# A change to a kernel

A Trainium2 kernel in raw Bass. Each change is traced through the code before it is run; then its result is given, and at the end why.

## The inputs

The reference program's inputs, by name, type and shape:

~~~text
x: float32 [4, 128, 128, 128]
L0_conv_ln0_g: float32 [128]
L0_conv_ln0_b: float32 [128]
L0_conv_ln1_g: float32 [128]
L0_conv_ln1_b: float32 [128]
L0_conv_ln2_g: float32 [128]
L0_conv_ln2_b: float32 [128]
L0_conv_W_out: float32 [128, 128]
L0_conv_W_whiten: float32 [128, 128]
L0_conv_W_key: float32 [512, 128]
L0_conv_W_recep: float32 [128, 128]
L0_conv_W_value: float32 [128, 512]
L0_ffn_W: float32 [128, 128]
L0_ffn_V: float32 [128, 128]
L0_ffn_gamma: float32 [128]
L0_ffn_beta: float32 [128]
~~~

## The kernel

This version passes the check below. Parts that the changes do not touch are left out, as marked.

~~~python
import concourse.bass as bass
from concourse import mybir
from contextlib import ExitStack
def metaformer_kernel(nc, x, ln0_g, ln0_b, ln1_g, ln1_b, ln2_g, ln2_b,
                      W_out, W_whiten, W_key, W_recep, W_value,
                      W_ffn, V_ffn, bn_gamma, bn_beta, out):
    f32, f32r, i32 = mybir.dt.float32, mybir.dt.float32r, mybir.dt.int32
    ALU, ACT, AX = mybir.AluOpType, mybir.ActivationFunctionType, mybir.AxisListType
    B, C, H, Wd = x.shape
    T = H * Wd
    N = 512
    NT = B * T // N
    TPB = T // N
    HB = W_key.shape[0] // C
    L = 16
    CPT = N // L
    NC = T // L
    BLK = N // C
    WARM = 14
    TOL = 2.0 ** -21
    G = 4
    GC = NC // G
    GT = TPB // G
    SPLIT = 1
    STAGE = 2
    STAGES = TPB // STAGE
    RING = 10
    EARLY = 8
    LN_EPS = 1e-5
    KAPPA = (1.0 + LN_EPS) ** -0.5
    EPS0 = LN_EPS * 1e-6 / (1.0 + LN_EPS)
    x_d = x.rearrange("b c h w -> b c (h w)")
    out_d = out.rearrange("b c h w -> b c (h w)")
    xp_d = nc.dram_tensor("x_prime", (C, NT * N), f32, kind="Internal").ap()
    wx_d = nc.dram_tensor("w_x", (C, NT * N), f32, kind="Internal").ap()
    ctx = ExitStack()
    with ctx:
        def sb(name, cols, dt=f32, rows=C):
            return ctx.enter_context(nc.sbuf_tensor(name, [rows, cols], dt))
        def sem(name):
            return ctx.enter_context(nc.semaphore(name))
        def sems(name, n):
            return [sem(f"{name}{i}") for i in range(n)]
# ... lines 44 to 53 left out
        rec_hi, rec_lo = sb("rec_hi", C, f32r), sb("rec_lo", C, f32r)
        wf_T = sb("wf_T", C)
        value_hi, value_lo = sb("value_hi", SPLIT * C, f32r), sb("value_lo", SPLIT * C, f32r)
        value_T = sb("value_T", (HB - SPLIT) * C)
# ... lines 58 to 65 left out
        def tile(n=1):
            at = arena_at[0]
            arena_at[0] += n
            return [arena[:, (at + k) * N:(at + k + 1) * N] for k in range(n)]
        x_in = tile(4)
        (xn,), (xg,), (u,) = (tile() for _ in range(3))
        t0, t1 = tile(2), tile(2)
        (sg,), (y1,), (gate,), (y2,) = (tile() for _ in range(4))
        xt = tile(4)
        relu = tile(HB)
        hid = tile(HB)
        recep = tile(2)
        (rkv,) = tile()
        xp = tile(2)
        (wn,) = tile()
        wx = tile(2)
        assert arena_at[0] <= TPB + (RING - EARLY) * STAGE
        last_xp, last_y = wx_buf[(B - 2) % 2], wx_buf[(B - 1) % 2]
        LNS = ("0", "1", "2", "e")
# ... lines 85 to 87 left out
        rs = {k: sb(f"rs{k}", BLK) for k in LNS}
        shift0 = sb("shift0", BLK)
        bn_parts = sb("bn_parts", NT * 6)
        bn_mv = sb("bn_mv", 2)
        bn_small = sb("bn_small", 3)
        bn_scale = sb("bn_scale", 1)
        bn_bias = sb("bn_bias", 1)
        zero_warm_y = [sb(f"warm_y{k}", 1 + NC) for k in range(2)]
        warm_y, first_y = [z[:, 1:1 + NC] for z in zero_warm_y], [z[:, 0:NC] for z in zero_warm_y]
        pre = sb("pre", NC)
        diff = ln0_rows
        agree = sb("agree", B)
        agree_all = sb("agree_all", 1)
        agree_f = sb("agree_f", 1, rows=1)
        agree_i = sb("agree_i", 1, i32, rows=1)
        banks = [ctx.enter_context(nc.psum_tensor(f"bank{k}", [C, N], f32)) for k in range(8)]
        p_x, p_u, p_xp, p_wx, p_ha, p_hb, p_y2, p_kv = banks
        p_hid = (p_hb, p_ha, p_y2, p_hb)
        rows_in, weights_in, pool_prep, dve_prep, pe_prep = (sem(n) for n in ("rows_in", "weights_in", "pool_prep", "dve_prep", "pe_prep"))
        x_loaded = sems("x_loaded", 4)
        xp_stored = sems("xp_stored", 2)
        wx_stored = sems("wx_stored", 2)
        var_ok = {k: sem(f"var{k}_ok") for k in LNS}
        mv_part = {k: sem(f"mv{k}_part") for k in LNS}
        aggr_turn = sem("aggr_turn")
        shift0_ok, u_ok, y2_ok, wn_ok, y2_lo_ok, rkv_ok, t1_ok, xt_ok, bn_ok = (
            sem(n) for n in ("shift0_ok", "u_ok", "y2_ok", "wn_ok", "y2_lo_ok", "rkv_ok", "t1_ok", "xt_ok", "bn_ok"))
        rs_ok = {k: sem(f"rs{k}_ok") for k in LNS}
        hid_lo_ok = sems("hid_lo_ok", SPLIT)
        xg_ok, t0_ok, gate_ok, xp_ok = (sem(n) for n in ("xg_ok", "t0_ok", "gate_ok", "xp_ok"))
        hid_hi_ok, hid_ok, sg_ok, y1_ok, xn_ok, y2_hi_ok, recep_ok, relu_ok, wx_ok = (
            sem(n) for n in ("hid_hi_ok", "hid_ok", "sg_ok", "y1_ok", "xn_ok", "y2_hi_ok", "recep_ok", "relu_ok", "wx_ok"))
        x_tr, t1_tr, xp_tr, u_tr, y2_tr, wn_tr = (
            sem(n) for n in ("x_tr", "t1_tr", "xp_tr", "u_tr", "y2_tr", "wn_tr"))
        att_mm, rec_mm, hid_mm, kva_mm, kv_mm, wx_mm = (
            sem(n) for n in ("att_mm", "rec_mm", "hid_mm", "kva_mm", "kv_mm", "wx_mm"))
        bn_dve, bn_pool, bn_ready = sem("bn_dve"), sem("bn_pool"), sem("bn_ready")
        wx_back = sems("wx_back", 2)
# ... lines 126 to 134 left out
        PREP_DMAS = 6 + 7
        LAG = 7
        FIRST = LAG + 3
        LOOP_END = (NT - FIRST) // 8 * 8
        def phase1(eng, step):
            for i in range(1, FIRST):
                step(0, i)
            with eng.Fori(0, LOOP_END - 7, 8) as base:
                for m in range(FIRST, FIRST + 8):
                    step(base, m)
            for i in range(FIRST + LOOP_END, NT + LAG):
                step(0, i)
        def live(base, n):
            return not isinstance(base, int) or 0 <= base + n < NT
        def wait(eng, s, count):
            if not isinstance(count, int) or count > 0:
                eng.wait_ge(s, count)
        def ring(base, m, size, each=16):
            return base * (each // size) + each * (m // size + 1)
        seq_wx = wx_even[:, 0:B * N].rearrange("c (b n) -> c b n", b=B)
# ... lines 155 to 157 left out
        def blocks(ap):
            return ap.rearrange("p (j c) -> p j c", c=C)
        def by_block(buf):
            return buf[:, :].rearrange("p (j k) -> p j k", j=BLK)
        def per_token(ap):
            return ap.unsqueeze(2).to_broadcast([C, BLK, C])
        def by_step(buf):
            return buf.rearrange("p (t s c) -> p t s c", s=L, c=CPT)
        def group_of(buf, g, s):
            return by_step(buf)[:, g * GT:(g + 1) * GT, bass.ds(s, 1), :].rearrange("p t s c -> p (t s) c")
        def wx_in(b):
            return 16 * ((TPB, 1)[b % 2] + STAGES * (b // 2))
        def stage(k):
            at = TPB + (k + RING - EARLY) % RING * STAGE
            return arena[:, at * N:(at + STAGE) * N]
        def by_dve(t):
            return t % 4 != 3
        def add_last(eng, t, done):
            at = last_xp[:, t * N:(t + 1) * N].rearrange("p (c s) -> p c s", s=L)
            eng.tensor_tensor(at, at, last_y[:, t * N:(t + 1) * N].rearrange("p (s c) -> p c s", c=CPT), ALU.add)\
               .then_inc(done, 1)
        def hidden_rest(eng, j, base, n):
            wait(eng, hid_ok, 4 * (base + n) + j + 1)
            wait(eng, hid_hi_ok, SPLIT * (base + n) + j + 1)
            wait(eng, kva_mm, base + n)
            eng.tensor_tensor(hid_lo[j], hid[j], hid_hi[j].bitcast(f32), ALU.subtract).then_inc(hid_lo_ok[j], 1)
        def cols(ap):
            return ap.rearrange("p (t c) -> p t c", c=CPT)
        block = ctx.enter_context(nc.Block())
        @block.sync
        def _(sp):
            SW = STAGE * N
            def stage_load(k):
                if k >= RING:
                    sp.wait_ge(stage_out[k % RING], 16 * (k // RING))
                sp.dma_start(stage(k), xp_d[:, k * SW:(k + 1) * SW]).then_inc(stage_in[k % RING], 16)
            def load_and_store(b, base, m):
                if live(base, m - 4):
                    wait(sp, xt_ok, base + m - 3)
                if live(base, m):
                    col = (base + m - b * TPB) * N
                    sp.dma_start(x_in[m % 4], x_d[b, :, bass.ds(col, N)]).then_inc(x_loaded[m % 4], 16)
                if live(base, m - 6):
                    wait(sp, xp_ok, base + m - 5)
                    sp.dma_start(xp_d[:, bass.ds((base + m - 6) * N, N)], xp[m % 2]).then_inc(xp_stored[m % 2], 16)
                if live(base, m - 8):
                    wait(sp, wx_ok, base + m - 7)
# ... lines 205 to 217 left out
            for b in range(B):
                if b == 3:
                    for s in xp_stored:
                        sp.wait_ge(s, 16 * TPB // 2)
                    for k in range(EARLY):
# ... lines 223 to 232 left out
            for m in range(NT, NT + 8):
                load_and_store(B - 1, 0, m)
            for s in xp_stored + wx_stored:
                sp.wait_ge(s, 16 * NT // 2)
            sp.wait_ge(bn_ok, NT)
# ... lines 238 to 240 left out
            for b in range(B - 1):
                for j in range(STAGES):
# ... lines 243 to 248 left out
                    if b + 2 < B:
                        sp.dma_start(free, wx_d[:, (b + 2) * T + at:(b + 2) * T + at + SW]).then_inc(wx_back[b % 2], 16)
                    else:
                        sp.dma_start(free, xp_d[:, (b + 1) * T + at:(b + 1) * T + at + SW]).then_inc(last_xp_in, 16)
                    if j >= 2 and j - 2 + RING < STAGES:
# ... lines 254 to 283 left out
        def _(pe):
            def turn(bank, tile):
                for j in range(BLK):
                    mm = pe.transpose(bank[:, j * C:(j + 1) * C], tile[:, j * C:(j + 1) * C], ident[:, :])
                return mm
            def mm3(bank, hi, lo, m_hi, m_lo, start=True, stop=True):
                pe.matmul(bank, lo, m_hi, start=start, stop=False)
                pe.matmul(bank, hi, m_lo, start=False, stop=False)
                return pe.matmul(bank, hi, m_hi, start=False, stop=stop)
            def mm_tokens(bank, tile, weights):
                for j in range(BLK):
                    mm = pe.matmul(bank[:, j * C:(j + 1) * C], tile[:, j * C:(j + 1) * C], weights,
                                   start=True, stop=True)
                return mm
            def step(base, m):
                n0, n1, n2, n3, n4, n5, n6 = (m - k for k in range(7))
                def hidden(j):
                    mm3(p_hid[j][:, :], key_hi[:, j * C:(j + 1) * C], key_lo[:, j * C:(j + 1) * C],
                        y2_hi[:, :], y2_lo[:, :]).then_inc(hid_mm, 1)
                def value(second):
                    for j in range(2 * second, 2 * second + 2):
                        if j < SPLIT:
                            wait(pe, hid_lo_ok[j], base + n4 + 1)
                            mm = mm3(p_kv[:, :], value_hi[:, j * C:(j + 1) * C], value_lo[:, j * C:(j + 1) * C],
                                     hid_hi[j], hid_lo[j], start=(j == 0), stop=False)
                        else:
                            wait(pe, hid_ok, 4 * (base + n4) + j + 1)
                            mm = pe.matmul(p_kv[:, :], value_T[:, (j - SPLIT) * C:(j - SPLIT + 1) * C], hid[j],
                                           start=(j == 0), stop=(j == HB - 1))
                    mm.then_inc(kv_mm if second else kva_mm, 1)
                if live(base, n0):
                    wait(pe, x_loaded[n0 % 4], ring(base, n0, 4))
                    wait(pe, xn_ok, base + n0)
                    turn(p_x, x_in[n0 % 4]).then_inc(x_tr, 1)
                if live(base, n3):
                    wait(pe, y2_ok, base + n3 + 1)
                    wait(pe, relu_ok, 4 * (base + n3) - 1)
                    turn(p_y2, y2).then_inc(y2_tr, 1)
                if live(base, n2):
                    wait(pe, gate_ok, base + n2 + 1)
                    if not live(base, n1):
                        wait(pe, t1_ok, base + n2)
                    mm_tokens(p_u, gate, out_T).then_inc(att_mm, 1)
                if live(base, n4):
                    wait(pe, rkv_ok, base + n4)
                    value(0)
                if live(base, n5):
                    wait(pe, xp_ok, base + n5 + 1)
                    if live(base, n5 - 2):
                        wait(pe, wx_ok, base + n5 - 1)
                    else:
                        wait(pe, mv_part["e"], 2 * (base + n5) - 1)
                    turn(p_xp, xp[n5 % 2]).then_inc(xp_tr, 1)
                if live(base, n4):
                    value(1)
                if live(base, n3):
                    wait(pe, y2_hi_ok, base + n3 + 1)
                    wait(pe, y2_lo_ok, base + n3 + 1)
                    mm3(p_ha[:, :], rec_hi[:, :], rec_lo[:, :], y2_hi[:, :], y2_lo[:, :]).then_inc(rec_mm, 1)
                    wait(pe, relu_ok, 4 * (base + n3))
                    hidden(0)
                if live(base, n1):
                    wait(pe, u_ok, base + n1 + 1)
                    wait(pe, t1_ok, base + n1)
                    turn(p_u, u).then_inc(u_tr, 1)
                if live(base, n2):
                    wait(pe, t1_ok, base + n2 + 1)
                    if live(base, n6):
                        wait(pe, wn_ok, base + n6 + 1)
                    else:
                        wait(pe, xt_ok, base + n2)
                    turn(p_wx, t1[n2 % 2]).then_inc(t1_tr, 1)
                if live(base, n3):
                    wait(pe, recep_ok, base + n3 + 1)
                    hidden(1)
                    hidden(2)
                if live(base, n6):
                    wait(pe, wn_ok, base + n6 + 1)
                    if live(base, n5):
                        wait(pe, mv_part["e"], 2 * (base + n5) + 1)
                    else:
                        wait(pe, wx_ok, base + n6)
                    turn(p_xp, wn).then_inc(wn_tr, 1)
                if live(base, n3):
                    wait(pe, relu_ok, 4 * (base + n3) + 1)
                    hidden(3)
                if live(base, n5):
                    if live(base, n2):
                        wait(pe, xt_ok, base + n2 + 1)
                    mm_tokens(p_wx, xp[n5 % 2], wf_T[:, :]).then_inc(wx_mm, 1)
            pe.wait_ge(pool_prep, 5)
            step(0, 0)
            pe.wait_ge(weights_in, 16 * PREP_DMAS)
            pe.wait_ge(xn_ok, 1)
            for j in range(HB):
                pe.transpose(p_x[:, j * C:(j + 1) * C], hid[0][:, j * C:(j + 1) * C], ident[:, :])
                pe.transpose(p_y2[:, j * C:(j + 1) * C], hid[1][:, j * C:(j + 1) * C], ident[:, :])
                mm = pe.transpose(p_xp[:, j * C:(j + 1) * C], hid[2][:, j * C:(j + 1) * C], ident[:, :])
            mm.then_inc(pe_prep, 1)
            pe.wait_ge(dve_prep, 7)
            pe.matmul(p_u[:, 0:C], center[:, :], ffn_T, start=True, stop=True)
            pe.matmul(p_ha[:, :], hid[3][:, 0:C], sg, start=True, stop=True)
            pe.matmul(p_hb[:, 0:C], hid[3][:, 0:C], rec_T, start=True, stop=True).then_inc(pe_prep, 1)
            pe.wait_ge(dve_prep, 12)
            for j in range(HB):
                pe.matmul(p_kv[:, j:j + 1], y1[:, j * C:(j + 1) * C], b2, start=True, stop=True)
            pe.matmul(p_kv[:, HB:HB + 1], gate[:, 0:C], b2, start=True, stop=True)
            pe.matmul(p_x[:, :], center[:, :], y2, start=True, stop=True)
            pe.matmul(p_y2[:, 0:C], center[:, :], u[:, 0:C], start=True, stop=True).then_inc(pe_prep, 1)
            pe.wait_ge(dve_prep, 17)
            phase1(pe, step)
            def v_y(g, y):
                pe.matmul(banks[g][:, 0:GC], V_T, y, start=True, stop=True).then_inc(z_mm[g], 1)
# ... lines 397 to 424 left out
        def _(dve):
            def sums(k, tile, base, n):
                wait(dve, mv_part[k], 2 * (base + n))
                for j in range(BLK):
                    s_ = dve.bn_stats(st[k][:, 6 * j:6 * j + 6], tile[:, j * C:(j + 1) * C])
                s_.then_inc(mv_part[k], 1)
            def mean_var(k, base, n):
                wait(dve, mv_part[k], 2 * (base + n) + 1)
                wait(dve, var_ok[k], base + n)
                dve.sem_inc(aggr_turn, 1)
                for j in range(BLK):
                    s_ = dve.bn_aggr(mv[k][:, 2 * j:2 * j + 2], st[k][:, 6 * j:6 * j + 6])
                s_.then_inc(mv_part[k], 1)
            def add_eps(k, eps, base, n):
                wait(dve, mv_part[k], 2 * (base + n) + 2)
                wait(dve, rs_ok[k], base + n)
                dve.tensor_scalar(veps[k][:, :], by_block(mv[k])[:, :, 1], eps, None, ALU.add).then_inc(var_ok[k], 1)
            def scale_tokens(dst, k, src):
                return dve.tensor_tensor(blocks(dst), blocks(src), per_token(rs[k][:, :]), ALU.mult)
            def step(base, m):
                n0, n1, n2, n3, n4, n5, n6, n7 = (m - k for k in range(8))
                if live(base, n0):
                    wait(dve, x_tr, base + n0 + 1)
                    sums("0", p_x, base, n0)
                    wait(dve, shift0_ok, base + n0)
                    mean_var("0", base, n0)
                    add_eps("0", EPS0, base, n0)
                if live(base, n2):
                    wait(dve, att_mm, base + n2 + 1)
                    wait(dve, t1_tr, base + n2 - 1)
                    wait(dve, y2_ok, base + n2 - 1)
                    dve.tensor_tensor(t1[n2 % 2], p_u[:, :], t0[n2 % 2], ALU.add).then_inc(t1_ok, 1)
                if live(base, n6):
                    wait(dve, rs_ok["e"], base + n6 + 1)
                    wait(dve, wx_mm, base + n6 + 1)
                    wait(dve, wn_tr, base + n6)
                    scale_tokens(wn, "e", p_wx[:, :]).then_inc(wn_ok, 1)
                if live(base, n0):
                    wait(dve, rs_ok["0"], base + n0 + 1)
                    wait(dve, xn_ok, base + n0)
                    dve.scalar_tensor_tensor(out=shift0[:, :], in0=by_block(mv["0"])[:, :, 0], scalar=-1.0,
                                             in1=rs["0"][:, :], op0=ALU.mult, op1=ALU.mult).then_inc(shift0_ok, 1)
                if live(base, n2):
                    wait(dve, t1_ok, base + n2 + 1)
                    sums("2", t1[n2 % 2], base, n2)
                if live(base, n3):
                    wait(dve, y2_hi_ok, base + n3 + 1)
                    wait(dve, hid_mm, 4 * (base + n3))
                    dve.tensor_tensor(y2_lo[:, :], p_y2[:, :], y2_hi[:, :].bitcast(f32), ALU.subtract)\
                       .then_inc(y2_lo_ok, 1)
                if live(base, n2):
                    mean_var("2", base, n2)
                if live(base, n1):
                    wait(dve, rs_ok["1"], base + n1 + 1)
                    wait(dve, u_tr, base + n1)
                    for j in range(BLK):
                        s_ = dve.tensor_scalar(u[:, j * C:(j + 1) * C], t0[n1 % 2][:, j * C:(j + 1) * C],
                                               mv["1"][:, 2 * j:2 * j + 1], rs["1"][:, j:j + 1],
                                               ALU.subtract, ALU.mult)
                    s_.then_inc(u_ok, 1)
                if live(base, n5):
                    wait(dve, xp_tr, base + n5 + 1)
                    sums("e", p_xp, base, n5)
                if live(base, n4):
                    wait(dve, kv_mm, base + n4 + 1)
                    wait(dve, recep_ok, base + n4 + 1)
                    wait(dve, xp_ok, base + n4)
                    dve.tensor_tensor(rkv, p_kv[:, :], recep[n4 % 2], ALU.mult).then_inc(rkv_ok, 1)
                if live(base, n2):
                    add_eps("2", LN_EPS, base, n2)
                if live(base, n5):
                    mean_var("e", base, n5)
                if live(base, n2):
                    wait(dve, t1_tr, base + n2 + 1)
                    wait(dve, xp_ok, base + n2 - 3)
                    dve.scalar_tensor_tensor(out=xt[n2 % 4], in0=p_wx[:, :], scalar=2.0, in1=x_in[n2 % 4],
                                             op0=ALU.mult, op1=ALU.add).then_inc(xt_ok, 1)
                if live(base, n0):
                    wait(dve, t0_ok, base + n0 + 1)
                    sums("1", t0[n0 % 2], base, n0)
                if live(base, n7):
                    wait(dve, wx_ok, base + n7 + 1)
                    dve.bn_stats(bn_parts[:, bass.ds((base + n7) * 6, 6)], wx[n7 % 2]).then_inc(bn_ok, 1)
                if live(base, n5):
                    add_eps("e", LN_EPS, base, n5)
                if live(base, n2):
                    wait(dve, rs_ok["2"], base + n2 + 1)
                    wait(dve, y2_tr, base + n2)
                    scale_tokens(y2, "2", t1[n2 % 2]).then_inc(y2_ok, 1)
                if live(base, n0):
                    wait(dve, u_ok, base + n0)
                    mean_var("1", base, n0)
                    add_eps("1", LN_EPS, base, n0)
            dve.wait_ge(pool_prep, 5)
            dve.tensor_scalar(center[:, :], ident[:, :], -1.0 / C, None, ALU.add).then_inc(dve_prep, 1)
            dve.wait_ge(rows_in, 32)
            dve.tensor_scalar(g0_row, g0_row, KAPPA, None, ALU.mult).then_inc(dve_prep, 1)
            step(0, 0)
            dve.wait_ge(weights_in, 16 * PREP_DMAS)
            dve.wait_ge(pe_prep, 1)
            dve.tensor_copy(sg, p_x[:, :]).then_inc(dve_prep, 1)
            dve.tensor_scalar(value_T[:, :], p_y2[:, SPLIT * C:], 2.0, None, ALU.mult).then_inc(dve_prep, 1)
            dve.tensor_scalar(value_hi[:, :], p_y2[:, 0:SPLIT * C], 2.0, None, ALU.mult).then_inc(dve_prep, 1)
            dve.tensor_copy(small_T[:, :], p_xp[:, :]).then_inc(dve_prep, 1)
            dve.wait_ge(dve_prep, 5)
            dve.scalar_tensor_tensor(out=value_lo[:, :], in0=p_y2[:, 0:SPLIT * C], scalar=2.0,
                                     in1=value_hi[:, :].bitcast(f32), op0=ALU.mult, op1=ALU.subtract)\
               .then_inc(dve_prep, 1)
            dve.wait_ge(pe_prep, 2)
            dve.tensor_copy(wf_T[:, :], p_u[:, 0:C]).then_inc(dve_prep, 1)
            dve.tensor_copy(y1, p_ha[:, :]).then_inc(dve_prep, 1)
            dve.tensor_copy(gate[:, 0:C], p_hb[:, 0:C]).then_inc(dve_prep, 1)
            dve.tensor_scalar(y2, p_ha[:, :], g2, None, ALU.mult).then_inc(dve_prep, 1)
            dve.tensor_scalar(u[:, 0:C], p_hb[:, 0:C], g2, None, ALU.mult).then_inc(dve_prep, 1)
            dve.wait_ge(pe_prep, 3)
            dve.tensor_copy(hid_bias[:, :], p_kv[:, 0:HB + 1]).then_inc(dve_prep, 1)
            dve.tensor_copy(key_hi[:, :], p_x[:, :]).then_inc(dve_prep, 1)
            dve.tensor_copy(rec_hi[:, :], p_y2[:, 0:C]).then_inc(dve_prep, 1)
            dve.wait_ge(dve_prep, 15)
            dve.tensor_tensor(key_lo[:, :], p_x[:, :], key_hi[:, :].bitcast(f32), ALU.subtract).then_inc(dve_prep, 1)
            dve.tensor_tensor(rec_lo[:, :], p_y2[:, 0:C], rec_hi[:, :].bitcast(f32), ALU.subtract).then_inc(dve_prep, 1)
            phase1(dve, step)
            dve.wait_ge(bn_ok, NT)
            dve.bn_aggr(bn_mv[:, :], bn_parts[:, :]).then_inc(bn_dve, 1)
            dve.wait_ge(bn_dve, 1)
            dve.tensor_scalar(bn_small[:, 0:1], bn_mv[:, 1:2], LN_EPS, None, ALU.add).then_inc(bn_dve, 1)
            dve.wait_ge(bn_pool, 1)
            dve.tensor_tensor(bn_scale[:, :], gamma, bn_small[:, 1:2], ALU.mult).then_inc(bn_dve, 1)
            dve.wait_ge(bn_dve, 3)
            dve.tensor_tensor(bn_small[:, 2:3], bn_mv[:, 0:1], bn_scale[:, :], ALU.mult).then_inc(bn_dve, 1)
            dve.wait_ge(bn_dve, 4)
            dve.tensor_tensor(bn_bias[:, :], beta, bn_small[:, 2:3], ALU.subtract).then_inc(bn_ready, 1)
            def all_agree(b):
                dve.wait_ge(checked, b + 1)
                dve.tensor_reduce(agree[:, b:b + 1], diff[:, :], AX.X, ALU.min).then_inc(agreed, 1)
            for b in range(B):
                buf = wx_buf[b % 2]
                done = b * (WARM - 1 + L)
                def argument(g, s, count):
                    dve.wait_ge(z_mm[g], count)
                    dve.scalar_tensor_tensor(out=cols(pre[:, g * GC:(g + 1) * GC]), in0=group_of(buf, g, s),
                                             scalar=bn_scale[:, 0:1], in1=cols(banks[g][:, 0:GC]),
                                             op0=ALU.mult, op1=ALU.add).then_inc(pre_ok[g], 1)
                dve.wait_ge(bn_ready, 1)
                dve.wait_ge(wx_back[b % 2], wx_in(b))
# ... lines 570 to 595 left out
            with dve.If_eq(ok, 0):
                dve.memset(seq_y_buf, 0.0).then_inc(seq_zero, 1)
                with dve.Fori(0, TPB) as t:
                    with dve.Fori(0, CPT) as c:
                        with dve.Fori(0, L) as s:
# ... lines 601 to 603 left out
                            dve.scalar_tensor_tensor(out=seq_pre_buf, in0=seq_wx[:, :, bass.ds(s * CPT + c, 1)]
                                                     .rearrange("p b o -> p (b o)"),
                                                     scalar=bn_scale[:, 0:1], in1=banks[3][:, 0:B],
                                                     op0=ALU.mult, op1=ALU.add).then_inc(seq_pre, 1)
                            dve.wait_ge(seq_y, k + 1)
                            at = seq_xp[:, :, bass.ds(c * L + s, 1)].rearrange("p b o -> p (b o)")
                            dve.tensor_tensor(at, at, seq_y_buf, ALU.add).then_inc(seq_add, 1)
            with dve.Else():
                dve.nop()
        @block.scalar
        def _(act):
            for k, v in enumerate((ln1_g, ln1_b, ln2_g, ln2_b, bn_gamma, bn_beta)):
                act.dma_start(vecs[:, k:k + 1], v.rearrange("(c o) -> c o", o=1)).then_inc(weights_in, 16)
            def step(base, m):
                n0, n1, _, n3, _, _, n6 = (m - k for k in range(7))
                def relus(blocks_):
                    for j in blocks_:
                        wait(act, hid_mm, 4 * (base + n3) + j + 1)
                        wait(act, hid_ok, 4 * (base + n3) - 3 + j)
                        if j < SPLIT:
                            wait(act, hid_hi_ok, SPLIT * (base + n3) - SPLIT + j + 1)
                        act.activation(relu[j], p_hid[j][:, :], ACT.Relu,
                                       bias=hid_bias[:, j:j + 1]).then_inc(relu_ok, 1)
                def squares(blocks_):
                    for j in blocks_:
                        wait(act, relu_ok, 4 * (base + n3) + j + 1)
                        if j < SPLIT:
                            wait(act, kva_mm, base + n3)
                            act.activation(hid_hi[j], relu[j], ACT.Square).then_inc(hid_hi_ok, 1)
                            wait(act, hid_lo_ok[j], base + n3)
                        else:
                            wait(act, kva_mm if j < 2 else kv_mm, base + n3)
                        act.activation(hid[j], relu[j], ACT.Square).then_inc(hid_ok, 1)
                if live(base, n3):
                    wait(act, y2_tr, base + n3 + 1)
                    wait(act, hid_mm, 4 * (base + n3))
                    act.activation(y2_hi[:, :], p_y2[:, :], ACT.Copy).then_inc(y2_hi_ok, 1)
                if live(base, n0):
                    wait(act, shift0_ok, base + n0 + 1)
                    wait(act, xg_ok, base + n0)
                    for j in range(BLK):
                        s_ = act.activation(xn[:, j * C:(j + 1) * C], p_x[:, j * C:(j + 1) * C], ACT.Identity,
                                            bias=shift0[:, j:j + 1], scale=rs["0"][:, j:j + 1])
                    s_.then_inc(xn_ok, 1)
                if live(base, n3):
                    wait(act, rec_mm, base + n3 + 1)
                    wait(act, rkv_ok, base + n3 - 1)
                    act.activation(recep[n3 % 2], p_ha[:, :], ACT.Sigmoid, bias=hid_bias[:, HB:HB + 1])\
                       .then_inc(recep_ok, 1)
                    relus((0,))
                if live(base, n1):
                    wait(act, u_tr, base + n1 + 1)
                    wait(act, gate_ok, base + n1)
                    act.activation(sg, p_u[:, :], ACT.Sigmoid, bias=b1, scale=g1).then_inc(sg_ok, 1)
                    act.activation(y1, p_u[:, :], ACT.Identity, bias=b1, scale=g1).then_inc(y1_ok, 1)
                if live(base, n3):
                    squares((0,))
                    relus((1,))
                    squares((1,))
                    relus((2,))
                if live(base, n6):
                    wait(act, wn_tr, base + n6 + 1)
                    wait(act, wx_stored[n6 % 2], ring(base, n6 - 2, 2))
                    wait(act, bn_ok, base + n6 - 1)
                    act.activation(wx[n6 % 2].rearrange("p (s c) -> p c s", c=CPT),
                                   p_xp[:, :].rearrange("p (c s) -> p c s", s=L), ACT.Copy).then_inc(wx_ok, 1)
                if live(base, n3):
                    relus((3,))
                    squares((2, 3))
            step(0, 0)
            act.wait_ge(dve_prep, 17)
            phase1(act, step)
            act.wait_ge(bn_ready, 1)
            for b in range(B):
                buf = wx_buf[b % 2]
                done = b * (WARM - 1 + L)
                def state(g, dst, count):
                    act.wait_ge(pre_ok[g], count)
                    act.activation(dst, cols(pre[:, g * GC:(g + 1) * GC]), ACT.Sigmoid, bias=bn_bias[:, 0:1])\
                       .then_inc(y_ok[g], 1)
                act.wait_ge(wx_back[b % 2], wx_in(b))
                if b > 1:
                    act.wait_ge(checked, b - 1)
                for g in range(G):
                    act.activation(cols(warm_y[b % 2][:, g * GC:(g + 1) * GC]), group_of(buf, g, L - WARM), ACT.Sigmoid,
                                   bias=bn_bias[:, 0:1], scale=bn_scale[:, 0:1]).then_inc(y_ok[g], 1)
# ... lines 690 to 707 left out
        def _(pool):
            pool.memset(ident[:, :], 0.0).then_inc(pool_prep, 1)
            pool.memset(neg_half[:, :], -0.5).then_inc(pool_prep, 1)
            for z in zero_warm_y:
                pool.memset(z[:, 0:1], 0.0).then_inc(pool_prep, 1)
            pool.wait_ge(pool_prep, 4)
            pool.affine_select(out=ident[:, :], in_=ident[:, :], compare_op=ALU.not_equal, fill=1.0,
                               base=0, pattern=[[-1, C]], channel_multiplier=1).then_inc(pool_prep, 1)
            def inv_root(k, readers, base, n):
                wait(pool, var_ok[k], base + n + 1)
                for s_ in readers:
                    wait(pool, s_, base + n)
                pool.tensor_tensor(rs[k][:, :], veps[k][:, :], neg_half[:, :], ALU.pow).then_inc(rs_ok[k], 1)
            def step(base, m):
                n0, n1, n2, n3, n4, n5 = (m - k for k in range(6))
                if live(base, n0):
                    inv_root("0", (xn_ok,), base, n0)
                if live(base, n1):
                    inv_root("1", (u_ok,), base, n1)
                if live(base, n0):
                    wait(pool, xn_ok, base + n0 + 1)
                    wait(pool, t0_ok, base + n0)
                    pool.tensor_tensor(xg, xn, g0_row, ALU.mult).then_inc(xg_ok, 1)
                    wait(pool, xg_ok, base + n0 + 1)
                    wait(pool, t1_ok, base + n0 - 1)
                    wait(pool, u_ok, base + n0 - 1)
                    pool.tensor_tensor(t0[n0 % 2], xg, b0_row, ALU.add).then_inc(t0_ok, 1)
                if live(base, n4):
                    wait(pool, rkv_ok, base + n4 + 1)
                    wait(pool, xt_ok, base + n4 + 1)
                    wait(pool, xp_stored[n4 % 2], ring(base, n4 - 2, 2))
                    wait(pool, wx_mm, base + n4 - 1)
                    pool.tensor_tensor(xp[n4 % 2], rkv, xt[n4 % 4], ALU.add).then_inc(xp_ok, 1)
                if live(base, n2):
                    inv_root("2", (y2_ok,), base, n2)
                if live(base, n1):
                    wait(pool, sg_ok, base + n1 + 1)
                    wait(pool, y1_ok, base + n1 + 1)
                    wait(pool, att_mm, base + n1)
                    pool.tensor_tensor(gate, y1, sg, ALU.mult).then_inc(gate_ok, 1)
                if live(base, n3):
                    hidden_rest(pool, 0, base, n3)
                if live(base, n5):
                    inv_root("e", (wn_ok,), base, n5)
            pool.wait_ge(dve_prep, 2)
            step(0, 0)
            pool.wait_ge(dve_prep, 17)
            phase1(pool, step)
            pool.wait_ge(bn_dve, 2)
            pool.tensor_tensor(bn_small[:, 1:2], bn_small[:, 0:1], neg_half[:, 0:1], ALU.pow).then_inc(bn_pool, 1)
            def compare(b):
                if b:
                    pool.wait_ge(agreed, b)
                pool.tensor_tensor(cols(diff[:, :]), by_step(wx_buf[b % 2])[:, :, L - 1, :], cols(warm_y[b % 2]),
                                   ALU.subtract).then_inc(checked_part, 1)
            def check(b):
                pool.wait_ge(checked_part, 2 * b + 1)
                pool.tensor_tensor(diff[:, :], diff[:, :], diff[:, :], ALU.mult).then_inc(checked_part, 1)
                pool.wait_ge(checked_part, 2 * b + 2)
                pool.tensor_scalar(diff[:, :], diff[:, :], TOL * TOL, None, ALU.is_le).then_inc(checked, 1)
            for b in range(B):
                for g in range(G):
                    pool.wait_ge(y_ok[g], (b + 1) * (WARM + L))
                if b < B - 1:
                    compare(b)
                    for t in range(TPB):
# ... lines 774 to 777 left out
                        pool.tensor_tensor(xp_, xp_, wx_buf[b % 2][:, t * N:(t + 1) * N]
                                           .rearrange("p (s c) -> p c s", c=CPT), ALU.add).then_inc(added, 1)
                    check(b)
            pool.wait_ge(last_xp_in, 16 * STAGES)
# ... lines 782 to 786 left out
_INS = ['x', 'L0_conv_ln0_g', 'L0_conv_ln0_b', 'L0_conv_ln1_g', 'L0_conv_ln1_b', 'L0_conv_ln2_g',
        'L0_conv_ln2_b', 'L0_conv_W_out', 'L0_conv_W_whiten', 'L0_conv_W_key', 'L0_conv_W_recep',
        'L0_conv_W_value', 'L0_ffn_W', 'L0_ffn_V', 'L0_ffn_gamma', 'L0_ffn_beta']
def kernel(**inputs):
# ... lines 791 to 795 left out
    for name in _INS:
        a = np.ascontiguousarray(inputs[name])
        arrays[f"in_{name}"] = a
        args.append(nc.dram_tensor(f"in_{name}", a.shape, mybir.dt.from_np(a.dtype), kind="ExternalInput").ap())
    out = nc.dram_tensor("out", arrays["in_x"].shape, mybir.dt.float32, kind="ExternalOutput")
# ... lines 801 to 804 left out
~~~

## The check

Each version is built for the chip and then run in the instruction-level simulator with its race detector on. The run must end, and the outputs must be finite and agree with the reference within bounds. A version can fail by a data race, a semaphore race, a deadlock, NaN or inf, wrong values, a read of memory that it has not written, or a refusal by the build. The simulator fills memory that was never written with NaN and refuses most reads of bytes that still belong to an earlier tile.

## Change 1, to the kernel above

~~~diff
--- before.py
+++ after.py
@@ -102,7 +102,7 @@
         agree_i = sb("agree_i", 1, i32, rows=1)
         banks = [ctx.enter_context(nc.psum_tensor(f"bank{k}", [C, N], f32)) for k in range(8)]
         p_x, p_u, p_xp, p_wx, p_ha, p_hb, p_y2, p_kv = banks
-        p_hid = (p_hb, p_ha, p_y2, p_hb)
+        p_hid = (p_hb, p_ha, p_hb, p_y2)
         rows_in, weights_in, pool_prep, dve_prep, pe_prep = (sem(n) for n in ("rows_in", "weights_in", "pool_prep", "dve_prep", "pe_prep"))
         x_loaded = sems("x_loaded", 4)
         xp_stored = sems("xp_stored", 2)
@@ -315,10 +315,6 @@
                     wait(pe, x_loaded[n0 % 4], ring(base, n0, 4))
                     wait(pe, xn_ok, base + n0)
                     turn(p_x, x_in[n0 % 4]).then_inc(x_tr, 1)
-                if live(base, n3):
-                    wait(pe, y2_ok, base + n3 + 1)
-                    wait(pe, relu_ok, 4 * (base + n3) - 1)
-                    turn(p_y2, y2).then_inc(y2_tr, 1)
                 if live(base, n2):
                     wait(pe, gate_ok, base + n2 + 1)
                     if not live(base, n1):
@@ -327,6 +323,19 @@
                 if live(base, n4):
                     wait(pe, rkv_ok, base + n4)
                     value(0)
+                if live(base, n3):
+                    wait(pe, y2_ok, base + n3 + 1)
+                    wait(pe, relu_ok, 4 * (base + n3))
+                    turn(p_y2, y2).then_inc(y2_tr, 1)
+                if live(base, n2):
+                    wait(pe, t1_ok, base + n2 + 1)
+                    if live(base, n6):
+                        wait(pe, wn_ok, base + n6 + 1)
+                    else:
+                        wait(pe, xt_ok, base + n2)
+                    turn(p_wx, t1[n2 % 2]).then_inc(t1_tr, 1)
+                if live(base, n4):
+                    value(1)
                 if live(base, n5):
                     wait(pe, xp_ok, base + n5 + 1)
                     if live(base, n5 - 2):
@@ -334,29 +343,24 @@
                     else:
                         wait(pe, mv_part["e"], 2 * (base + n5) - 1)
                     turn(p_xp, xp[n5 % 2]).then_inc(xp_tr, 1)
-                if live(base, n4):
-                    value(1)
                 if live(base, n3):
                     wait(pe, y2_hi_ok, base + n3 + 1)
                     wait(pe, y2_lo_ok, base + n3 + 1)
                     mm3(p_ha[:, :], rec_hi[:, :], rec_lo[:, :], y2_hi[:, :], y2_lo[:, :]).then_inc(rec_mm, 1)
-                    wait(pe, relu_ok, 4 * (base + n3))
                     hidden(0)
                 if live(base, n1):
                     wait(pe, u_ok, base + n1 + 1)
                     wait(pe, t1_ok, base + n1)
                     turn(p_u, u).then_inc(u_tr, 1)
-                if live(base, n2):
-                    wait(pe, t1_ok, base + n2 + 1)
-                    if live(base, n6):
-                        wait(pe, wn_ok, base + n6 + 1)
+                if live(base, n5):
+                    if live(base, n2):
+                        wait(pe, xt_ok, base + n2 + 1)
                     else:
-                        wait(pe, xt_ok, base + n2)
-                    turn(p_wx, t1[n2 % 2]).then_inc(t1_tr, 1)
+                        wait(pe, wn_ok, base + n5)
+                    mm_tokens(p_wx, xp[n5 % 2], wf_T[:, :]).then_inc(wx_mm, 1)
                 if live(base, n3):
                     wait(pe, recep_ok, base + n3 + 1)
                     hidden(1)
-                    hidden(2)
                 if live(base, n6):
                     wait(pe, wn_ok, base + n6 + 1)
                     if live(base, n5):
@@ -366,11 +370,8 @@
                     turn(p_xp, wn).then_inc(wn_tr, 1)
                 if live(base, n3):
                     wait(pe, relu_ok, 4 * (base + n3) + 1)
+                    hidden(2)
                     hidden(3)
-                if live(base, n5):
-                    if live(base, n2):
-                        wait(pe, xt_ok, base + n2 + 1)
-                    mm_tokens(p_wx, xp[n5 % 2], wf_T[:, :]).then_inc(wx_mm, 1)
             pe.wait_ge(pool_prep, 5)
             step(0, 0)
             pe.wait_ge(weights_in, 16 * PREP_DMAS)
@@ -446,34 +447,43 @@
                 if live(base, n0):
                     wait(dve, x_tr, base + n0 + 1)
                     sums("0", p_x, base, n0)
-                    wait(dve, shift0_ok, base + n0)
-                    mean_var("0", base, n0)
-                    add_eps("0", EPS0, base, n0)
                 if live(base, n2):
                     wait(dve, att_mm, base + n2 + 1)
                     wait(dve, t1_tr, base + n2 - 1)
                     wait(dve, y2_ok, base + n2 - 1)
                     dve.tensor_tensor(t1[n2 % 2], p_u[:, :], t0[n2 % 2], ALU.add).then_inc(t1_ok, 1)
+                if live(base, n0):
+                    wait(dve, shift0_ok, base + n0)
+                    mean_var("0", base, n0)
                 if live(base, n6):
                     wait(dve, rs_ok["e"], base + n6 + 1)
                     wait(dve, wx_mm, base + n6 + 1)
                     wait(dve, wn_tr, base + n6)
                     scale_tokens(wn, "e", p_wx[:, :]).then_inc(wn_ok, 1)
                 if live(base, n0):
+                    add_eps("0", EPS0, base, n0)
+                if live(base, n2):
+                    wait(dve, t1_ok, base + n2 + 1)
+                    sums("2", t1[n2 % 2], base, n2)
+                if live(base, n2):
+                    mean_var("2", base, n2)
+                if live(base, n0):
                     wait(dve, rs_ok["0"], base + n0 + 1)
                     wait(dve, xn_ok, base + n0)
                     dve.scalar_tensor_tensor(out=shift0[:, :], in0=by_block(mv["0"])[:, :, 0], scalar=-1.0,
                                              in1=rs["0"][:, :], op0=ALU.mult, op1=ALU.mult).then_inc(shift0_ok, 1)
                 if live(base, n2):
-                    wait(dve, t1_ok, base + n2 + 1)
-                    sums("2", t1[n2 % 2], base, n2)
+                    add_eps("2", LN_EPS, base, n2)
                 if live(base, n3):
                     wait(dve, y2_hi_ok, base + n3 + 1)
                     wait(dve, hid_mm, 4 * (base + n3))
                     dve.tensor_tensor(y2_lo[:, :], p_y2[:, :], y2_hi[:, :].bitcast(f32), ALU.subtract)\
                        .then_inc(y2_lo_ok, 1)
                 if live(base, n2):
-                    mean_var("2", base, n2)
+                    wait(dve, t1_tr, base + n2 + 1)
+                    wait(dve, xp_ok, base + n2 - 3)
+                    dve.scalar_tensor_tensor(out=xt[n2 % 4], in0=p_wx[:, :], scalar=2.0, in1=x_in[n2 % 4],
+                                             op0=ALU.mult, op1=ALU.add).then_inc(xt_ok, 1)
                 if live(base, n1):
                     wait(dve, rs_ok["1"], base + n1 + 1)
                     wait(dve, u_tr, base + n1)
@@ -482,38 +492,32 @@
                                                mv["1"][:, 2 * j:2 * j + 1], rs["1"][:, j:j + 1],
                                                ALU.subtract, ALU.mult)
                     s_.then_inc(u_ok, 1)
-                if live(base, n5):
-                    wait(dve, xp_tr, base + n5 + 1)
-                    sums("e", p_xp, base, n5)
                 if live(base, n4):
                     wait(dve, kv_mm, base + n4 + 1)
                     wait(dve, recep_ok, base + n4 + 1)
                     wait(dve, xp_ok, base + n4)
                     dve.tensor_tensor(rkv, p_kv[:, :], recep[n4 % 2], ALU.mult).then_inc(rkv_ok, 1)
-                if live(base, n2):
-                    add_eps("2", LN_EPS, base, n2)
                 if live(base, n5):
-                    mean_var("e", base, n5)
-                if live(base, n2):
-                    wait(dve, t1_tr, base + n2 + 1)
-                    wait(dve, xp_ok, base + n2 - 3)
-                    dve.scalar_tensor_tensor(out=xt[n2 % 4], in0=p_wx[:, :], scalar=2.0, in1=x_in[n2 % 4],
-                                             op0=ALU.mult, op1=ALU.add).then_inc(xt_ok, 1)
-                if live(base, n0):
-                    wait(dve, t0_ok, base + n0 + 1)
-                    sums("1", t0[n0 % 2], base, n0)
+                    wait(dve, xp_tr, base + n5 + 1)
+                    sums("e", p_xp, base, n5)
                 if live(base, n7):
                     wait(dve, wx_ok, base + n7 + 1)
                     dve.bn_stats(bn_parts[:, bass.ds((base + n7) * 6, 6)], wx[n7 % 2]).then_inc(bn_ok, 1)
-                if live(base, n5):
-                    add_eps("e", LN_EPS, base, n5)
                 if live(base, n2):
                     wait(dve, rs_ok["2"], base + n2 + 1)
                     wait(dve, y2_tr, base + n2)
                     scale_tokens(y2, "2", t1[n2 % 2]).then_inc(y2_ok, 1)
+                if live(base, n5):
+                    mean_var("e", base, n5)
+                if live(base, n0):
+                    wait(dve, t0_ok, base + n0 + 1)
+                    sums("1", t0[n0 % 2], base, n0)
                 if live(base, n0):
                     wait(dve, u_ok, base + n0)
                     mean_var("1", base, n0)
+                if live(base, n5):
+                    add_eps("e", LN_EPS, base, n5)
+                if live(base, n0):
                     add_eps("1", LN_EPS, base, n0)
             dve.wait_ge(pool_prep, 5)
             dve.tensor_scalar(center[:, :], ident[:, :], -1.0 / C, None, ALU.add).then_inc(dve_prep, 1)
@@ -661,15 +665,15 @@
                     relus((1,))
                     squares((1,))
                     relus((2,))
+                    squares((2,))
+                    relus((3,))
+                    squares((3,))
                 if live(base, n6):
                     wait(act, wn_tr, base + n6 + 1)
                     wait(act, wx_stored[n6 % 2], ring(base, n6 - 2, 2))
                     wait(act, bn_ok, base + n6 - 1)
                     act.activation(wx[n6 % 2].rearrange("p (s c) -> p c s", c=CPT),
                                    p_xp[:, :].rearrange("p (c s) -> p c s", s=L), ACT.Copy).then_inc(wx_ok, 1)
-                if live(base, n3):
-                    relus((3,))
-                    squares((2, 3))
             step(0, 0)
             act.wait_ge(dve_prep, 17)
             phase1(act, step)
@@ -724,6 +728,8 @@
                     inv_root("0", (xn_ok,), base, n0)
                 if live(base, n1):
                     inv_root("1", (u_ok,), base, n1)
+                if live(base, n2):
+                    inv_root("2", (y2_ok,), base, n2)
                 if live(base, n0):
                     wait(pool, xn_ok, base + n0 + 1)
                     wait(pool, t0_ok, base + n0)
@@ -732,14 +738,6 @@
                     wait(pool, t1_ok, base + n0 - 1)
                     wait(pool, u_ok, base + n0 - 1)
                     pool.tensor_tensor(t0[n0 % 2], xg, b0_row, ALU.add).then_inc(t0_ok, 1)
-                if live(base, n4):
-                    wait(pool, rkv_ok, base + n4 + 1)
-                    wait(pool, xt_ok, base + n4 + 1)
-                    wait(pool, xp_stored[n4 % 2], ring(base, n4 - 2, 2))
-                    wait(pool, wx_mm, base + n4 - 1)
-                    pool.tensor_tensor(xp[n4 % 2], rkv, xt[n4 % 4], ALU.add).then_inc(xp_ok, 1)
-                if live(base, n2):
-                    inv_root("2", (y2_ok,), base, n2)
                 if live(base, n1):
                     wait(pool, sg_ok, base + n1 + 1)
                     wait(pool, y1_ok, base + n1 + 1)
@@ -749,6 +747,12 @@
                     hidden_rest(pool, 0, base, n3)
                 if live(base, n5):
                     inv_root("e", (wn_ok,), base, n5)
+                if live(base, n4):
+                    wait(pool, rkv_ok, base + n4 + 1)
+                    wait(pool, xt_ok, base + n4 + 1)
+                    wait(pool, xp_stored[n4 % 2], ring(base, n4 - 2, 2))
+                    wait(pool, wx_mm, base + n4 - 1)
+                    pool.tensor_tensor(xp[n4 % 2], rkv, xt[n4 % 4], ALU.add).then_inc(xp_ok, 1)
             pool.wait_ge(dve_prep, 2)
             step(0, 0)
             pool.wait_ge(dve_prep, 17)
~~~

### Trace

1. The diff in order.
 - `p_hid` becomes (p_hb, p_ha, p_hb, p_y2).
 - PE: `turn(p_y2)` moves behind `value(0)` with wait `relu_ok 4*n3`. `turn(p_wx, t1)` and `value(1)` move ahead of `turn(p_xp, xp)`. `mm_tokens(p_wx)` moves behind `turn(p_u)` and gains an else wait, `wn_ok n5`. `hidden(2)` moves behind `relu_ok 4*n3+1`.
 - DVE: the stages are permuted (t1, the mv/veps of "0", "2", "e" and "1", shift0, xt, rkv, y2, bn_stats).
 - ACT: relus and squares run to 3 before the `wx` copy.
 - Pool: `inv_root("2")` moves earlier and the `xp` add goes last.
 - No shape, space or new name changes.

2. Does the second use of p_hb overwrite unread data? For tile 3 at m=6, `hidden(0)` writes p_hb after PE has waited `relu_ok 12`, so all four relus of tile 2 are done. `hidden(2)` waits `relu_ok 13`, which is relu(0) of tile 3. Closed for p_hb.

3. p_y2 now carries hidden(3). Its earlier readers are the `y2_hi` copy (ACT) and `y2_lo` (DVE). PE waited `y2_hi_ok n3+1` and `y2_lo_ok n3+1` before mm3. The next `turn(p_y2)` waits `relu_ok 4*n3`, which includes relu(3) of the previous tile. The old `-1` would have been too small; the new count fits. p_ha: mm3 follows the same full relu wait, and hidden(1) waits `recep_ok n3+1`.

4. p_wx at m=10: `turn(t1 of 8)` overwrites the product of tile 4 and waits `wn_ok 5`, exact. `mm_tokens` of tile 5 waits `xt_ok 9`, exact. At m<6 no product exists and `xt_ok n2` covers the previous xt. Drain, m=NT+2: n2 is dead and n5=NT-3. The bank holds the product of NT-4, and `wn_ok NT-3` covers that. The operand xp was waited for at `xp_ok n5+1` in the same step.

5. p_xp: `turn(xp)` of tile m-5 overwrites wn of tile m-7, waiting `wx_ok m-6`. At m=6 the else gives `mv_part["e"] >= 1`, sums of tile 0. `turn(wn)` waits `mv_part["e"] 2*n5+1`. p_u: `mm_tokens` waits the gate, hence sg and y1 reads; `turn(u)` waits `t1_ok n1`. p_kv: `value(0)` waits `rkv_ok n4`; only other banks are written between its halves.

6. Could moving the xp add last form a cycle? Pool at step m waits `var_ok["e"] n5+1`. DVE gives that after `sums("e")`, which needs `xp_tr` of tile m-5, from xp made by Pool in step m-1. DVE's `t0_ok` wait needs Pool's t0, ahead of this. `rs_ok["2"]` comes from the moved inv_root, whose veps is written early by DVE. No backward edge there.

7. PE against DVE. `turn(p_wx)` needs wn, which needs `wx_mm m-5` (step m-1) and `rs_ok["e"]` (Pool m-1). `y2_lo` precedes xt; y2_lo needs `turn(p_y2)`, and xt needs `turn(p_wx)`, both before PE's `y2_lo_ok` wait. shift0 needs `xn_ok n0`, last step. u follows xt, and needs `rs_ok["1"]` from Pool's second item. rkv needs `kv_mm m-3`, given before PE's `turn(p_xp)`. `sums("e")` follows, and PE asks for it only at `turn(wn)`. All forward.

8. ACT: relu(2) waits `hid_mm 4*n3+3`, now behind `turn(wn)`. That needs DVE up to `sums("e")`, whose recep wait is for tile m-4, already done. squares(2) waits `kv_mm n3`, given by `value(1)` in the same step. The late wx copy is needed by DVE `wx_ok n7+1` and PE `wx_ok n5-1` only a step later. Pool hid_lo needs square 0 only. No cycle.

9. SBUF reuse. `mean_var("0")` waits `shift0_ok n0`, and `mean_var("1")` waits `u_ok n0`. veps writes wait rs_ok, and rs writes wait xn_ok, u_ok, y2_ok, wn_ok. y2 waits `y2_tr n2`, after tile m-3 was turned. t1 waits `t1_tr n2-1` and `y2_ok n2-1`, covering tile m-4. xt waits `xp_ok n2-3`. rkv waits `xp_ok n4`. xp waits `wx_mm n4-1` and its store. Same-engine DVE chains keep their mv_part waits, as the Trainium skill's VectorE page requires for a read after write.

10. SP: the store of tile m-6 needs xp from step m-2, and x_in reuse needs `xt_ok m-3`; both stay behind. The kernel is partly left out (the SP lines on wx stores and early loads), but the printed counts are untouched. At the start, step(0,0) leaves the tile-0 chain in its order, and `dve_prep 17` guards the prepared banks.

11. Forecast: a pass. The riskiest access is hidden(3) in p_y2, closed by `wait(pe, relu_ok, 4 * (base + n3))` and the y2_hi/y2_lo waits. Next is the drain product in p_wx, closed by `wait(pe, wn_ok, base + n5)`.

Verdict before the run: it passes the check (chance of passing: 91 in 100).

### Result

The version passed the check.

## Why change 1 passed

A near version failed with a data race:

~~~text
PsumBankConflict: PSUM bank conflict (core 0): PE WRITE(bank3) and the earlier DVE READ(bank3) both use PSUM bank 3, partitions 0-31, and nothing orders them: the earlier instruction is DVE instruction #6136 and engine PE is only synchronized with DVE instructions through #6135.
Prior Instruction I-5999 : DVE TensorTensor wait:S[wn_tr]>=125 out=[dt.float32@arena_set+16384:[[26624, 128], [1, 512]]] in=[dt.float32@bank3_set:[[512, 128], [1, 512]], dt.float32@rse_set:[[4, 128], [1, 4], [0, 128]]] op=AluOpType.mult  update:S[wn_ok]++1
[cut]
~~~

From that version to this one:

~~~diff
--- before.py
+++ after.py
@@ -356,4 +356,6 @@
                     if live(base, n2):
                         wait(pe, xt_ok, base + n2 + 1)
+                    else:
+                        wait(pe, wn_ok, base + n5)
                     mm_tokens(p_wx, xp[n5 % 2], wf_T[:, :]).then_inc(wx_mm, 1)
                 if live(base, n3):
~~~

The weakest place is bank 3, `p_wx`, in the drain. `mm_tokens(p_wx, ...)` of tile m-5 overwrites the product that DVE reads in `scale_tokens(wn, "e", p_wx[:, :])` for tile m-6.

In the unchanged kernel `mm_tokens` stood last, behind the `wn_ok n6 + 1` wait of `turn(p_xp, wn)`. The change lifts it above that wait. While n2 is live, `wn_ok n6 + 1` before `turn(p_wx, ...)` and `xt_ok n2 + 1` still cover it. At m = NT+2 n2 is dead, but `y2_lo_ok n3 + 1` follows that step's `wn` in DVE order. At m = NT+3 n3 is dead too, and `rkv_ok n4` reaches only the previous DVE step. There the added else, `wait(pe, wn_ok, base + n5)`, is the only cover: the count m-5 means `wn` of tile m-6 is done.

The near version differs only in lacking this else. Its message names the bank-3 read with `wait:S[wn_tr]>=125`, which is tile 125. The write is likely `mm_tokens` of tile 126 at m = 131, which fits NT+3 with NT = 128. The deciding rule comes from the message and the Trainium skill's PSUM page: two engines on one bank and quadrant must be ordered.

On a chip. No chip run of this version is shown, and a pass in the simulator leaves that open.

The trace in hindsight. The forecast was right. Step 4 decided it: it took up the drain, saw that n2 is dead, and closed the overwrite of the previous product with `wn_ok NT-3` at m = NT+2. Step 11 named the same line. Step 4 worked m = NT+2, where `y2_lo_ok` would also have held the order; the first trip that hangs on the else alone, m = NT+3, was not traced. The pass settles the deadlock doubts of steps 6 to 8 for the simulator. Step 10 rested partly on left-out SP lines for the wx stores and early loads.

To carry over. When a PSUM write is moved ahead of a wait in a software pipeline, check every drain step where `live(...)` drops the stages whose waits had covered the bank's last reader, past the first such step.
